# A change to a kernel

A Trainium2 kernel in raw Bass. Each change is traced through the code before it is run; then its result is given, and at the end why.

## The inputs

From the reference program:

~~~python
kernel_name = 'mk_early_fusion_d1_tok_img1024_r4_2d6fa3'
~~~

The reference program's inputs, by name, type and shape:

~~~text
x: float32 [16, 3, 96, 96]
txt: float32 [16, 77, 256]
L0_tok_ln1_g: float32 [768]
L0_tok_ln1_b: float32 [768]
L0_tok_W_proj: float32 [768, 256]
L0_tok_b_proj: float32 [256]
L0_tok_ln2_g: float32 [256]
L0_tok_ln2_b: float32 [256]
L0_tok_cls_token: float32 [1, 1, 256]
L0_tok_pos_emb: float32 [1, 37, 256]
L0_attn_W_dq: float32 [128, 256]
L0_attn_W_uq: float32 [256, 128]
L0_attn_W_dkv: float32 [128, 256]
L0_attn_W_uk: float32 [256, 128]
L0_attn_W_uv: float32 [256, 128]
L0_attn_W_o: float32 [256, 256]
L0_ffn_Wg: float32 [8, 256, 256]
L0_ffn_Wu: float32 [8, 256, 256]
L0_ffn_Wd: float32 [8, 256, 256]
L0_ffn_Wr: float32 [256, 8]
L0_ffn_temperature: float32 [1]
~~~

## The kernel

This version passes the check below. Parts that the changes do not touch are left out, as marked.

~~~python
from contextlib import ExitStack
import concourse.bass as bass
from concourse import mybir
F32 = mybir.dt.float32
F32R = mybir.dt.float32r
BF16 = mybir.dt.bfloat16
I32 = mybir.dt.int32
ALU = mybir.AluOpType
ACT = mybir.ActivationFunctionType
AX = mybir.AxisListType
NI = 16
NPATCH = 36
NTXT = 77
T = 1 + NPATCH + NTXT
C = 256
KT = C // 128
PD = 768
PT = PD // 128
G = NI // 2
GP = 2 * NPATCH
TG = 2 * T
NC = NI // 4
TC = 4 * T
NH = 16
HS = C // NH
L = 128
NPAIR = NH // 2
NE = 8
EW = 6 * C
# ... lines 30 to 32 left out
REP = 4
AW = 3 * C + 2 * NPAIR * 128
LEAD = 8
# ... lines 36 to 38 left out
def settle(eng, past):
    eng.sem_inc(past, 1)
class Steps:
    def __init__(self, eng, sem, start=0):
        self.eng, self.sem, self.start, self.n = eng, sem, start, 0
# ... lines 44 to 51 left out
def three_pass(pe, out, whi, wlo, xhi, xlo, first, last):
    pe.matmul(out, whi, xhi, start=first, stop=False)
    pe.matmul(out, wlo, xhi, start=False, stop=False)
    return pe.matmul(out, whi, xlo, start=False, stop=last)
def build(nc, patches, txt, by_column, W_proj, by_row, pos_emb, first_token, attn_weights, expert_weights,
          Wr, temperature, out):
    wscratch = nc.dram_tensor("routing_rows", (NI, NE, T), F32, kind="Internal").ap()
    with ExitStack() as ctx:
        def sb(where, name, shape, dt=F32):
            return where.enter_context(nc.sbuf_tensor(name, shape, dt))
        def sem(name):
            return ctx.enter_context(nc.semaphore(name))
        def psum(name, width):
            return ctx.enter_context(nc.psum_tensor(name, [128, width], F32))
        ring = [psum(f"ring{i}", 1024) for i in range(2)]
        trans = psum("trans", 512)
        proj_a = psum("proj_a", 512)
        proj_b = psum("proj_b", 512)
        psY = psum("psY", 512)
        h = sb(ctx, "h", [T, NI, C])
        wh = sb(ctx, "expert_w_hi", [128, NE * EW], F32R)
        ident = sb(ctx, "ident", [128, 128])
        ident_b = sb(ctx, "ident_b", [128, 128], BF16)
        stats = sb(ctx, "stats", [128, 4, 12])
        mv = sb(ctx, "mv", [128, NI + G, 2])
        rstd = sb(ctx, "rstd", [128, NI + G])
        offset = sb(ctx, "offset", [128, NI + G])
        nt = sb(ctx, "newton", [128, 2, NI + G])
        early = ExitStack()
        praw = sb(early, "praw", [GP, G, PD])
        z = sb(early, "z", [GP, G, C])
        raw = sb(early, "raw", [128, 8 * C])
        aT = sb(early, "aT", [128, KT, C])
        early.close()
        wl = sb(ctx, "expert_w_lo", [128, NE * EW], F32R)
        upto_attention = ExitStack()
        stage = sb(upto_attention, "stage", [128, EW])
# ... lines 89 to 123 left out
        x2n = [sb(ctx, f"x2n{b}", [T, 2, C]) for b in range(2)]
        x2h = sb(ctx, "x2h", [128, KT, NI * T], F32R)
        x2l = sb(ctx, "x2l", [128, KT, NI * T], F32R)
        wr_raw = sb(ctx, "wr_raw", [128, KT, NE])
        wrh = sb(ctx, "wrh", [128, KT, 128], F32R)
        wrl = sb(ctx, "wrl", [128, KT, 128], F32R)
        temp = sb(ctx, "temp", [128, 2])
        lgT = sb(ctx, "lgT", [NE, TC])
# ... lines 132 to 135 left out
        wrow = [sb(ctx, f"wrow{b}", [1, TC]) for b in range(2)]
        wb = [sb(ctx, f"wb{b}", [128, TC]) for b in range(2)]
        sg = [sb(ctx, f"sg{m}", [128, TC]) for m in range(2)]
        wu = [sb(ctx, f"wu{m}", [128, TC]) for m in range(2)]
        hf = [sb(ctx, f"hf{m}", [128, TC]) for m in range(2)]
        hh = [sb(ctx, f"hh{b}", [128, 2, TC], F32R) for b in range(2)]
        hl = [sb(ctx, f"hl{b}", [128, 2, TC], F32R) for b in range(2)]
        oT = sb(ctx, "oT", [128, 2, TC])
        res = sb(ctx, "res", [T, 4, C])
# ... lines 145 to 175 left out
        sp_past = sem("sp_past")
        pool_past = sem("pool_past")
        act_past = sem("act_past")
        tiles_set = sem("tiles_set")
        xn_ready = sem("xn_ready")
# ... lines 181 to 189 left out
        qkl_ready = sem("qkl_ready")
        v_ready = sem("v_ready")
# ... lines 192 to 194 left out
        m_ps = sem("m_ps")
        mh_ready = sem("mh_ready")
        ml_ready = sem("ml_ready")
        mdiag_ready = sem("mdiag_ready")
        st_ps = sem("st_ps")
        exp_done = sem("exp_done")
        pv_done = sem("pv_done")
        rden_ready = sem("rden_ready")
        y_done = sem("y_done")
        y_added = sem("y_added")
        stage_in = sem("stage_in")
        wh_ready = sem("wh_ready")
        wl_ready = sem("wl_ready")
        wr_in = sem("wr_in")
# ... lines 209 to 215 stand in the diff
        x2h_ready = sem("x2h_ready")
        x2l_ready = sem("x2l_ready")
        lgT_ps = sem("lgT_ps")
        lgT_ready = sem("lgT_ready")
        lg_ps = sem("lg_ps")
        lg_ready = sem("lg_ready")
        route_exp = sem("route_exp")
# ... lines 223 to 227 left out
        wrow_in = [sem(f"wrow_in{b}") for b in range(2)]
        wb_ready = sem("wb_ready")
        gu_ps = sem("gu_ps")
        sg_ready = sem("sg_ready")
        wu_ready = sem("wu_ready")
        hf_ready = sem("hf_ready")
        hh_ready = sem("hh_ready")
        hl_ready = sem("hl_ready")
        down_done = sem("down_done")
# ... lines 237 to 253 left out
        def heads_of(x):
            return x.rearrange("p (h d) -> p h d", d=HS).unsqueeze(2).to_broadcast([128, NH, REP, HS])
        raw_dkvT, raw_dqT, raw_uqT, raw_dq, raw_uk, raw_uv = (raw[:, j * C:(j + 1) * C] for j in range(6))
        raw_o = raw[:, 6 * C:8 * C]
        def expert_w(w, e, part, k, m):
# ... lines 259 to 265 stand in the diff
        def over_groups(eng, body):
            with eng.Fori(0, G // 2 - 1) as i:
                for b in range(2):
                    body(2 * i + b, b, True, True)
            body(G - 2, 0, True, False)
            body(G - 1, 1, False, False)
        def proj_bank(s):
            return (proj_b, proj_a)[s % 2]
# ... lines 274 to 276 left out
        def _(sp):
            for led in leading:
                sp.sem_inc(led, LEAD)
            def patches_in(i):
                sp.dma_start(praw[:, 4 * i:4 * i + 4, :],
                             patches[4 * i:4 * i + 4].rearrange("g p d -> p g d")).then_inc(patch_in[i], 16)
            patches_in(0)
            sp.dma_start(raw[:, :], attn_weights).then_inc(attw_in, 16)
            sp.dma_start(column[:, :], by_column).then_inc(emb_w_in, 16)
            sp.dma_start(wproj[:, :, :], W_proj.rearrange("(k p) n -> p k n", p=128)).then_inc(emb_w_in, 16)
            patches_in(1)
            sp.dma_start(rows[:, :, :].rearrange("p a c -> p (a c)"), by_row.partition_broadcast(GP)).then_inc(emb_w_in, 16)
            sp.dma_start(pos[0:NPATCH, :], pos_emb[0, 1:, :]).then_inc(emb_w_in, 16)
            sp.dma_start(pos[NPATCH:GP, :], pos_emb[0, 1:, :]).then_inc(emb_w_in, 16)
            sp.dma_start(cls[0:1, 0:2, :].rearrange("p a c -> p (a c)"), first_token).then_inc(cls_in, 16)
            for i in range(2):
                sp.dma_start(h[1 + NPATCH:T, 8 * i:8 * i + 8, :],
                             txt[8 * i:8 * i + 8].rearrange("b t c -> t b c")).then_inc(text_in, 16)
            sp.wait_ge(cls_made, 1)
            sp.dma_start(h[0:1, :, :], cls[0:1, 2:3, :].to_broadcast([1, NI, C])).then_inc(cls_put, 16)
            with sp.Fori(0, G // 2) as i:
                for b in range(2):
                    sp.wait_ge(emb_ready, LEAD + 2 * i + b + 1)
                    settle(sp, sp_past)
                    for m in range(2):
                        sp.dma_start(h[1:1 + NPATCH, bass.ds(4 * i + 2 * b + m, 1), :],
                                     emb[b][m * NPATCH:(m + 1) * NPATCH, :].unsqueeze(1)
                                     ).then_inc(emb_put[b], 16)
            with sp.Fori(0, NE) as e:
                sp.wait_ge(wl_ready, LEAD + e)
                settle(sp, sp_past)
                sp.dma_start(stage[:, :].unsqueeze(1), expert_weights[:, bass.ds(e, 1), :]).then_inc(stage_in, 16)
            sp.wait_ge(y_added, LEAD + NI)
            sp.wait_ge(wl_ready, LEAD + NE)
            sp.dma_start(wr_raw[:, :, :], Wr.rearrange("(k p) n -> p k n", p=128)).then_inc(wr_in, 16)
            sp.dma_start(temp[:, 0:1], temperature.partition_broadcast(128)).then_inc(wr_in, 16)
# ... lines 313 to 333 stand in the diff
            pool.memset(ident[:, :], 1.0).then_inc(ones_set, 1)
            pool.memset(ident_b[:, :], 1.0).then_inc(ones_set, 1)
            pool.memset(causal[:, :, :], 0.0).then_inc(ones_set, 1)
            pool.memset(causal_t[:, :, :], 0.0).then_inc(ones_set, 1)
            pool.memset(pick[:, :, :].bitcast(F32), 1.0).then_inc(ones_set, 1)
            pool.wait_ge(ones_set, 5)
            for t in (ident, ident_b):
# ... lines 341 to 357 left out
            pool.tensor_tensor(attw_l[:, 0:2 * C], raw[:, 0:2 * C], attw_h[:, 0:2 * C].bitcast(F32),
                               ALU.subtract).then_inc(attw_ready, 1)
            pool.tensor_tensor(repeated(attw_l, 0), heads_of(raw_uqT), repeated(attw_h, 0).bitcast(F32),
                               ALU.subtract).then_inc(attw_ready, 1)
            pool.wait_ge(emb_w_in, 16 * 5)
            pool.tensor_tensor(posb[:, :], pos[:, :], rows[:, 2, :], ALU.add).then_inc(posb_ready, 1)
            pool.wait_ge(posb_ready, 1)
            with pool.Fori(0, G // 2) as i:
                for b in range(2):
                    pool.wait_ge(zg_ready, 2 * i + b + 1)
# ... lines 368 to 383 stand in the diff
                for e in range(NE):
                    n = NE * c + e
                    pool.wait_ge(wrow_in[e % 2], 16 * (4 * c + e // 2 + 1))
                    if e >= 2:
                        pool.wait_ge(wu_ready, LEAD + 2 * n - 2)
                    else:
                        pool.wait_ge(wu_ready, LEAD + 2 * NE * c)
                    settle(pool, pool_past)
                    pool.partition_broadcast(wb[e % 2][:, :], wrow[e % 2][0:1, :]).then_inc(wb_ready, 1)
                    for m in range(2):
                        pool.wait_ge(sg_ready, LEAD + 2 * n + m + 1)
                        pool.wait_ge(wu_ready, LEAD + 2 * n + m + 1)
                        if e >= 1:
                            pool.wait_ge(hl_ready, LEAD + 2 * n + m - 1)
                        else:
                            pool.wait_ge(hl_ready, LEAD + 2 * n)
                        pool.tensor_tensor(hf[m][:, :], sg[m][:, :], wu[m][:, :], ALU.mult).then_inc(hf_ready, 1)
        @block.scalar
        def _(act):
            def norm(dst, src, at):
                w = src.shape[0]
                at = bass.ds(at, 1)
                return act.activation(dst, src[:, at, :].rearrange("p a c -> p (a c)"), ACT.Identity,
                                      scale=rstd[0:w, at], bias=offset[0:w, at])
            act.wait_ge(attw_in, 16)
            act.copy(attw_h[:, 0:2 * C], raw[:, 0:2 * C]).then_inc(attw3_hi, 1)
            act.copy(repeated(attw_h, 0), heads_of(raw_uqT)).then_inc(attw3_hi, 1)
            act.wait_ge(aT_ps, 1)
            act.mul(aT[:, :, :].rearrange("p k n -> p (k n)"), ring[0][:, 0:512], HS ** -0.5).then_inc(aT_ready, 1)
            act.wait_ge(kv_ps, 1)
            act.copy(repeated(attw_h, 1), heads_of(ring[0][:, 512:512 + C])).then_inc(attw_hi, 1)
            act.copy(veff(attw_h), ring[0][:, 512 + C:1024]).then_inc(attw_hi, 1)
            for half in range(2):
                act.wait_ge(ln1_ready, half + 1)
                for b in range(4):
                    act.wait_ge(pnT_ps, LEAD + 4 * half + b - 3)
                    norm(pn[b][:, :], praw, 4 * half + b).then_inc(pn_ready, 1)
            act.wait_ge(ln_ready, 1)
            act.wait_ge(pnT_ps, LEAD + G)
            act.wait_ge(emb_ps, LEAD + G)
            def normalised(g):
                act.wait_ge(xt_ps, LEAD + g)
                settle(act, act_past)
                for m in range(2):
                    norm(xn[:, m, :], h, 2 * g + m).then_inc(xn_ready, 1)
            def high_x(g):
                act.wait_ge(xt_ps, LEAD + g + 1)
                act.wait_ge(cd_ps, LEAD + g)
                act.copy(xh[:, :, :], trans[:, 0:2 * TG].rearrange("p (k t) -> p k t", k=KT)).then_inc(xh_ready, 1)
            def high_latents(g):
                act.wait_ge(cd_ps, LEAD + g + 1)
                act.wait_ge(v_ps, LEAD + g)
                act.copy(cdh[:, :, :], proj_a[:, 0:2 * TG].rearrange("p (k t) -> p k t", k=2)).then_inc(cdh_ready, 1)
            def high_qk(g, b, s):
# ... lines 438 to 440 left out
                act.copy(stacked(b, s), proj_bank(s)[:, 0:2 * TG].rearrange("p (k t) -> p k t", k=2)).then_inc(qkh_ready, 1)
            def values_out(g, b):
                act.wait_ge(v_ps, LEAD + g + 1)
                act.wait_ge(pv_done, LEAD + 4 * (g - 1))
                act.copy(vals[b][:, :, :, 0:HS], proj_b[0:T, 0:2 * C].rearrange("p (m h d) -> p m h d", m=2, h=NH)).then_inc(v_ready, 1)
            def high_maxima(g):
                act.wait_ge(m_ps, LEAD + g + 1)
                act.wait_ge(mdiag_ready, LEAD + g)
                act.copy(mrow[:, :], trans[:, 0:T]).then_inc(mh_ready, 1)
            def exponentials(g, u):
                act.wait_ge(st_ps, LEAD + 4 * g + u + 1)
                act.wait_ge(pv_done, LEAD + 4 * g + u - 1)
                act.activation(probs[u % 2][:, :, :, :].rearrange("k a j q -> k a (j q)"),
                               ring[u % 2][0:T, :].rearrange("p (a x) -> p a x", a=2)[:, :, 0:4 * T],
                               ACT.Exp).then_inc(exp_done, 1)
            def group(g, b, ahead, further):
# ... lines 457 to 480 left out
                settle(act, act_past)
                act.copy(wh[:, bass.ds(g * EW, EW)], stage[:, :]).then_inc(wh_ready, 1)
# ... lines 483 to 489 left out
            high_x(1)
            high_latents(1)
            act.wait_ge(ln_ready, 2)
            high_qk(1, 1, 0)
            over_groups(act, group)
# ... lines 495 to 525 stand in the diff
            act.activation(rt[:, 4, :], rt[:, 3, :], ACT.Exp, scale=-1.0 / 0.1).then_inc(route_exp, 1)
            act.activation(rt[:, 5, :], rt[:, 3, :], ACT.Exp, scale=-1.0 / 0.3).then_inc(route_exp, 1)
            act.wait_ge(wT_ps, 1)
            act.copy(wT[:, :], psY[:, 256:256 + T]).then_inc(wT_ready, 1)
            with act.Fori(0, NC) as c:
                for e in range(NE):
                    n = NE * c + e
                    act.wait_ge(hf_ready, LEAD + 2 * n)
                    for m in range(2):
                        act.wait_ge(gu_ps, 2 * n + m + 1)
                        act.activation(sg[m][:, :], ring[m][:, 0:TC], ACT.Silu).then_inc(sg_ready, 1)
                    act.wait_ge(down_done, LEAD + (n - 1 if e else n))
                    for m in range(2):
                        act.wait_ge(hf_ready, LEAD + 2 * n + m + 1)
                        act.copy(hh[e % 2][:, m, :], hf[m][:, :]).then_inc(hh_ready, 1)
                act.wait_ge(down_done, LEAD + NE * c + NE)
                act.wait_ge(o_ps, LEAD + c)
                act.copy(oT[:, 0, :], trans[:, 0:TC]).then_inc(oT_ready0, 1)
        @block.vector
        def _(dve):
            step = Steps(dve, dve_step)
# ... lines 547 to 554 left out
            def rsqrt(width, first, n):
                at = slice(first, first + n)
                v, yy, t = nt[0:width, 0, at], rstd[0:width, at], nt[0:width, 1, at]
                step.join()
                step.then(dve.tensor_scalar(v, mv[0:width, at, 1:2].rearrange("p a c -> p (a c)"), EPS, None, ALU.add))
                step.then(dve.tensor_scalar(yy.bitcast(I32), v.bitcast(I32), -0.5, RSQRT_SEED, ALU.mult, ALU.add))
                for _ in range(3):
                    step.then(dve.tensor_tensor(t, yy, yy, ALU.mult))
                    step.then(dve.scalar_tensor_tensor(t, t, -0.5, v, ALU.mult, ALU.mult))
                    step.then(dve.scalar_tensor_tensor(yy, t, 1.5, yy, ALU.add, ALU.mult))
                step.then(dve.scalar_tensor_tensor(offset[0:width, at], mv[0:width, at, 0:1].rearrange("p a c -> p (a c)"),
                                                   -1.0, yy, ALU.mult, ALU.mult))
            def token_moments(half, ready):
                for i in (2 * half, 2 * half + 1):
                    step.join()
                    moments(range(4 * i, 4 * i + 4), lambda j, q: h[:, 4 * i + j, :], T, 1)
                rsqrt(T, 8 * half, 8)
                dve.sem_inc(ready, 1)
            for i in range(2):
# ... lines 574 to 579 left out
                dve.sem_inc(ln1_ready, 1)
            dve.wait_ge(attw_hi, 2)
            dve.tensor_tensor(repeated(attw_l, 1), heads_of(ring[0][:, 512:512 + C]), repeated(attw_h, 1).bitcast(F32),
                              ALU.subtract).then_inc(attw_ready, 1)
# ... lines 584 to 632 left out
            dve.wait_ge(emb_ps, LEAD + G)
            def low_x(g):
                dve.wait_ge(xh_ready, g + 1)
                dve.tensor_tensor(xl[:, :, :], trans[:, 0:2 * TG].rearrange("p (k t) -> p k t", k=KT),
                                  xh[:, :, :].bitcast(F32), ALU.subtract).then_inc(xl_ready, 1)
            def low_latents(g):
                dve.wait_ge(cdh_ready, g + 1)
                dve.tensor_tensor(cdl[:, :, :], proj_a[:, 0:2 * TG].rearrange("p (k t) -> p k t", k=2),
                                  cdh[:, :, :].bitcast(F32), ALU.subtract).then_inc(cdl_ready, 1)
            def low_qk(g, b, s):
                dve.wait_ge(qkh_ready, 8 * g + s + 1)
                at = 2 * PT + s // 4
                dve.scalar_tensor_tensor(stacked(b, s), stacked(b, s).bitcast(F32), column[:, at:at + 1],
                                         proj_bank(s)[:, 0:2 * TG].rearrange("p (k t) -> p k t", k=2),
                                         ALU.mult, ALU.add).then_inc(qkl_ready, 1)
            def maximum(g, u):
                m, half = u // 2, u % 2
                if u == 0:
                    dve.wait_ge(m_ps, LEAD + g)
# ... lines 652 to 656 left out
            def low_maxima(g):
                dve.wait_ge(mh_ready, g + 1)
                for at in (0, 64):
                    dve.tensor_tensor(mrow[at + 32:at + 64, :], trans[at:at + 32, 0:T],
                                      mrow[at:at + 32, :].bitcast(F32), ALU.subtract).then_inc(ml_ready, 1)
                dve.wait_ge(ml_ready, LEAD + 2 * g + 2)
                dve.wait_ge(st_ps, LEAD + 4 * g)
                dve.tensor_tensor(mdiag[:, :, :], mrow[:, :].bitcast(F32).unsqueeze(1).to_broadcast([128, 4, T]),
                                  column[:, 2 * PT + 2:2 * PT + 6].unsqueeze(2).to_broadcast([128, 4, T]),
                                  ALU.mult).then_inc(mdiag_ready, 1)
            def divide(g, m):
                dve.wait_ge(pv_done, LEAD + 4 * g + 2 * m + 2)
                heads = psY[0:T, 0:NH * (HS + 1)].rearrange("p (h d) -> p h d", h=NH)
                dve.reciprocal(rden[:, m, :], heads[:, :, HS:HS + 1].rearrange("p h d -> p (h d)")).then_inc(rden_ready, 1)
                dve.wait_ge(rden_ready, 2 * g + m + 1)
                dve.wait_ge(y_added, LEAD + 2 * g + m - 1)
                dve.tensor_tensor(y[:, m, :].rearrange("p (h d) -> p h d", h=NH), heads[:, :, 0:HS],
                                  rden[:, m, :].unsqueeze(2).to_broadcast([T, NH, HS]), ALU.mult).then_inc(y_done, 1)
            def group(g, b, ahead, further):
# ... lines 676 to 684 left out
                if further:
                    low_x(g + 2)
                    low_latents(g + 2)
                if ahead:
                    maximum(g + 1, 0)
# ... lines 690 to 695 stand in the diff
                low_qk(0, 0, s)
            low_x(1)
            low_latents(1)
            for b in range(2):
                dve.wait_ge(emb_put[b], LEAD + 128)
            token_moments(1, ln_ready)
            for b in range(2):
                dve.memset(vals[b][:, :, :, HS:HS + 1], 1.0).then_inc(tiles_set, 1)
            dve.memset(mx[:, :], 0.0).then_inc(tiles_set, 1)
            dve.wait_ge(tiles_set, 3)
# ... lines 706 to 725 stand in the diff
            def by_image(k):
# ... lines 727 to 733 stand in the diff
            step.then(dve.reciprocal(grid(2), grid(1)))
            step.then(dve.tensor_scalar(grid(7), grid(2), -GOLDEN_CENTER, None, ALU.add))
            dve.scalar_tensor_tensor(grid(3), grid(7), -1.0, grid(7), ALU.mult, ALU.max).then_inc(dist_ready, 1)
            step.then(dve.tensor_scalar(grid(6), grid(2), GOLDEN_LOWER, None, ALU.is_ge))
            step.then(dve.scalar_tensor_tensor(grid(6), grid(2), GOLDEN_UPPER, grid(6), ALU.is_le, ALU.mult))
            dve.wait_ge(route_exp, 3)
            step.then(dve.tensor_tensor(grid(4), grid(4), grid(6), ALU.mult))
            step.then(dve.tensor_reduce(rs[:, 0, :], by_image(4), AX.X, ALU.add))
            step(dve.tensor_scalar(rs[:, 1, :], rs[:, 0, :], 1e-8, None, ALU.is_lt))
            step(dve.tensor_scalar(rs[:, 2, :], rs[:, 0, :], 1e-8, None, ALU.is_ge))
            dve.wait_ge(descend_set, NE)
            step.then(dve.tensor_copy(grid(7), grid(5)))
            for k in (8, 9):
                step.then(dve.tensor_reduce(rs[:, 3, :], by_image(7), AX.X, ALU.max))
                step.then(dve.tensor_tensor(by_image(k), by_image(7), spread(3), ALU.is_equal))
                step.then(dve.tensor_tensor(by_image(k), by_image(k), descend[:, :, :], ALU.mult))
                step.then(dve.tensor_reduce(rs[:, 3, :], by_image(k), AX.X, ALU.max))
                step.then(dve.tensor_tensor(by_image(k), by_image(k), spread(3), ALU.is_equal))
                step.then(dve.scalar_tensor_tensor(grid(7), grid(k), -4.0, grid(7), ALU.mult, ALU.add))
            step.then(dve.tensor_tensor(grid(8), grid(8), grid(9), ALU.add))
            step.then(dve.tensor_tensor(grid(5), grid(5), grid(8), ALU.mult))
            def normalise(k):
                step.then(dve.tensor_reduce(rs[:, 3, :], by_image(k), AX.X, ALU.add))
                step.then(dve.tensor_scalar(rs[:, 3, :], rs[:, 3, :], 1e-8, None, ALU.max))
                step.then(dve.reciprocal(rs[:, 3, :], rs[:, 3, :]))
                return dve.tensor_tensor(by_image(k), by_image(k), spread(3), ALU.mult)
            step.then(normalise(5))
            step.then(dve.tensor_tensor(by_image(5), by_image(5), spread(1), ALU.mult))
            step.then(dve.tensor_tensor(by_image(4), by_image(4), spread(2), ALU.mult))
            step.then(dve.tensor_tensor(grid(4), grid(4), grid(5), ALU.add))
            normalise(4).then_inc(route_done, 1)
            with dve.Fori(0, NC) as c:
                for e in range(NE):
                    n = NE * c + e
                    dve.wait_ge(wb_ready, LEAD + n + 1)
                    for m in range(2):
                        dve.wait_ge(gu_ps, 2 * n + m + 1)
                        dve.tensor_tensor(wu[m][:, :], ring[m][:, 512:512 + TC], wb[e % 2][:, :], ALU.mult).then_inc(wu_ready, 1)
                    for m in range(2):
                        dve.wait_ge(hh_ready, 2 * n + m + 1)
                        dve.tensor_tensor(hl[e % 2][:, m, :], hf[m][:, :], hh[e % 2][:, m, :].bitcast(F32),
                                          ALU.subtract).then_inc(hl_ready, 1)
                dve.wait_ge(down_done, LEAD + NE * c + NE)
                dve.wait_ge(o_ps, LEAD + c)
                dve.tensor_copy(oT[:, 1, :], proj_a[:, 0:TC]).then_inc(oT_ready1, 1)
                dve.wait_ge(o_ps, LEAD + c + 1)
                dve.wait_ge(out_sent, LEAD + 16 * c)
                for half, ps in enumerate((proj_b, psY)):
                    dve.tensor_tensor(res[:, 2 * half:2 * half + 2, :], h[:, bass.ds(4 * c + 2 * half, 2), :],
                                      ps[0:T, :].rearrange("p (i n) -> p i n", i=2), ALU.add).then_inc(res_ready, 1)
        @block.tensor
        def _(pe):
            pe.wait_ge(attw_in, 16)
            for m in range(KT):
                last = pe.matmul(ring[0][:, m * C:(m + 1) * C], raw_uqT[:, m * 128:(m + 1) * 128],
                                 raw_dq, start=True, stop=True)
            last.then_inc(aT_ps, 1)
            pe.wait_ge(aT_ready, 1)
            for at, w, x in ((512, raw_uk, aT[:, :, :].rearrange("p k n -> p (k n)")), (512 + C, raw_uv, raw_o)):
                for k in range(KT):
                    last = pe.matmul(ring[0][:, at:at + C], w[:, k * L:(k + 1) * L], x[:, k * C:(k + 1) * C], start=(k == 0), stop=(k == KT - 1))
            last.then_inc(kv_ps, 1)
            pe.wait_ge(ident_ready, 4)
            pe.wait_ge(emb_w_in, 16 * 5)
            def patch_transposes(g, k):
                pe.wait_ge(pn_ready, g + 1)
                pe.wait_ge(zs_ready, LEAD + g - 1)
                for n in range(PT):
                    last = pe.transpose((trans, proj_a)[k % 2][:, n * GP:(n + 1) * GP], pn[k][:, n * 128:(n + 1) * 128],
                                        ident[0:GP, 0:GP])
                last.then_inc(pnT_ps, 1)
            def embed(g, k):
                pe.wait_ge(zT_ready, g + 1)
                pe.wait_ge(z_ready, LEAD + g - 1)
                for n in range(PT):
                    last = pe.matmul((proj_b, psY)[k % 2][0:GP, 0:C], zT[k % 2][:, n, :], wproj[:, n, :],
                                     start=(n == 0), stop=(n == PT - 1))
                last.then_inc(emb_ps, 1)
# ... lines 812 to 818 left out
            pe.wait_ge(z_ready, LEAD + G)
            pe.wait_ge(pick_ready, 8)
            def tokens_transposed(g):
                pe.wait_ge(xn_ready, 2 * g + 2)
                pe.wait_ge(ml_ready, LEAD + 2 * (g - 1))
                for m in range(2):
                    for k in range(KT):
                        last = pe.transpose(trans[:, k * TG + m * T:k * TG + (m + 1) * T],
                                            xn[:, m, k * 128:(k + 1) * 128], ident[0:T, 0:T])
                last.then_inc(xt_ps, 1)
            def latents(g, j):
                if j == 0:
                    pe.wait_ge(xh_ready, g + 1)
                    pe.wait_ge(xl_ready, g + 1)
                    pe.wait_ge(qkl_ready, LEAD + 8 * g)
                w = (dkv, dq)[j]
                for k in range(KT):
                    last = three_pass(pe, proj_a[:, j * TG:(j + 1) * TG], w(attw_h, k), w(attw_l, k),
                                      xh[:, k, :], xl[:, k, :], k == 0, k == KT - 1)
                if j == 1:
                    last.then_inc(cd_ps, 1)
            def project_qk(g, s):
                if s == 0:
                    pe.wait_ge(cdh_ready, g + 1)
                    pe.wait_ge(cdl_ready, g + 1)
                    pe.wait_ge(v_ready, LEAD + g)
# ... lines 845 to 847 left out
                for k in range(2):
                    w = (attw_h, attw_l)
                    last = three_pass(pe, proj_bank(s)[:, k * TG:(k + 1) * TG],
# ... lines 851 to 853 left out
            def project_v(g):
                pe.wait_ge(qkl_ready, LEAD + 8 * g + 7)
                for m in range(2):
# ... lines 857 to 860 left out
                    last = pe.matmul(o, cl, veff(attw_h), start=False, stop=True)
                last.then_inc(v_ps, 1)
            def score(g, b, u, q_first):
                m, half = u // 2, u % 2
# ... lines 865 to 868 left out
                for j in range(4):
                    for par in range(2):
# ... lines 871 to 874 left out
                        last = pe.matmul(o, w, x, start=False, stop=(q_first and j == 3), skip_group_check=True)
                if not q_first:
                    if u == 0:
                        pe.wait_ge(mdiag_ready, LEAD + g + 1)
                    for par in range(2):
                        last = pe.matmul(ring[u % 2][0:T, par * 512:par * 512 + 4 * T], pick[64 * par:64 * par + 64, u, :],
# ... lines 881 to 900 left out
            def weighted(g, b, u, part):
                m, half = u // 2, u % 2
                if part == 0:
                    pe.wait_ge(tiles_set, 3)
                    pe.wait_ge(exp_done, LEAD + 4 * g + u + 1)
                    if u == 0:
                        pe.wait_ge(v_ready, LEAD + g + 1)
                    if half == 0:
                        pe.wait_ge(y_done, LEAD + 2 * g + m)
                for j in range(2 * part, 2 * part + 2):
                    for par in range(2):
                        head = 2 * (4 * half + j) + par
                        last = pe.matmul(psY[0:T, head * (HS + 1):(head + 1) * (HS + 1)], probs[u % 2][:, par, j, :],
                                         vals[b][:, m, head, :], start=True, stop=True)
                if part == 1:
                    last.then_inc(pv_done, 1)
# ... lines 917 to 958 left out
                project_qk(0, s)
            project_v(0)
            tokens_transposed(1)
            latents(1, 0)
            latents(1, 1)
# ... lines 964 to 993 stand in the diff
                for m in range(2):
                    pe.wait_ge(sg_ready, LEAD + (2 * n + m - 1 if e else 2 * n))
                    pe.wait_ge(wu_ready, LEAD + (2 * n + m - 1 if e else 2 * n))
                    for part in range(2):
                        for k in range(KT):
                            last = three_pass(pe, ring[m][:, part * 512:part * 512 + TC], expert_w(wh, e, part, k, m),
                                              expert_w(wl, e, part, k, m), x2h[:, k, at], x2l[:, k, at],
                                              k == 0, k == KT - 1)
                    last.then_inc(gu_ps, 1)
            def down(c, e):
                n = NE * c + e
                if e == 0:
                    pe.wait_ge(oT_ready0, LEAD + c)
                    pe.wait_ge(oT_ready1, LEAD + c)
                pe.wait_ge(hh_ready, 2 * n + 2)
                pe.wait_ge(hl_ready, LEAD + 2 * n + 2)
                for m in range(2):
                    for k in range(2):
                        last = three_pass(pe, (trans, proj_a)[m][:, 0:TC], expert_w(wh, e, 2, k, m),
                                          expert_w(wl, e, 2, k, m), hh[e % 2][:, k, :], hl[e % 2][:, k, :],
# ... lines 1014 to 1025 stand in the diff
                for m in range(4):
                    for k in range(2):
                        last = pe.transpose((proj_b, psY)[m // 2][0:T, (m % 2) * C + k * 128:(m % 2) * C + (k + 1) * 128],
                                            oT[:, k, m * T:(m + 1) * T], ident[:, :])
                last.then_inc(o_ps, 1)
            gate_up(0, 0)
# ... lines 1032 to 1037 stand in the diff
def kernel(x, txt, L0_tok_ln1_g, L0_tok_ln1_b, L0_tok_W_proj, L0_tok_b_proj, L0_tok_ln2_g, L0_tok_ln2_b,
           L0_tok_cls_token, L0_tok_pos_emb, L0_attn_W_dq, L0_attn_W_uq, L0_attn_W_dkv, L0_attn_W_uk,
           L0_attn_W_uv, L0_attn_W_o, L0_ffn_Wg, L0_ffn_Wu, L0_ffn_Wd, L0_ffn_Wr, L0_ffn_temperature):
    import numpy as np
    import concourse.bacc as bacc
    from concourse.bass_utils import run_bass_kernel_spmd
    patches = np.asarray(x).reshape(NI, 3, 6, 16, 6, 16).transpose(0, 2, 4, 3, 5, 1).reshape(G, GP, PD)
# ... lines 1045 to 1048 left out
    copy = np.arange(128) // HS % REP
    low = -np.stack([copy >= 2, copy % 2 == 1], 1).astype(np.float32)
# ... lines 1051 to 1074 left out
~~~

## The check

Each version is built for the chip and then run in the instruction-level simulator with its race detector on. The run must end, and the outputs must be finite and agree with the reference within bounds. A version can fail by a data race, a semaphore race, a deadlock, NaN or inf, wrong values, a read of memory that it has not written, or a refusal by the build. The simulator fills memory that was never written with NaN and refuses most reads of bytes that still belong to an earlier tile. The race detector takes semaphore waits and drains, with what follows from them, as order. Queue order serves between TensorE's matmuls and transposes, except in the row-tile case below; on another engine it does not order a compute instruction's write after an earlier compute instruction's read, whatever the distance. It also counts as data races, when nothing orders them, two engines on one PSUM bank and 32-partition quadrant, reads included; two matmuls from different row tiles of one tiling mode into one bank and quadrant; and two Pool instructions in which different Q7 cores both read or both write the same 16 partitions, the cores being counted from each operand's start partition. A wait on an engine's compute instruction covers its earlier compute instructions. Most reads of SBUF or PSUM bytes last written under another tensor's name are refused, padding included.

## Change 1, to the kernel above

~~~diff
--- before.py
+++ after.py
@@ -209,7 +209,8 @@
         wr_cleared = sem("wr_cleared")
         wrh_ready = sem("wrh_ready")
         wr_ready = sem("wr_ready")
-        ln3_stat = sem("ln3_stat")
+        stat3_ready = sem("stat3_ready")
+        mv3_ready = sem("mv3_ready")
         ln3_ready = sem("ln3_ready")
         x2n_ready = sem("x2n_ready")
         x2t_ps = sem("x2t_ps")
@@ -259,7 +260,7 @@
             at = e * EW + part * KT * C + k * C + m * 128
             return w[:, at:at + 128]
         leading = [zs_ready, emb_ps, z_ready, emb_ready, pnT_ps, *emb_put, xt_ps, cd_ps, v_ps, st_ps, pv_done,
-                      ml_ready, mdiag_ready, qkl_ready, v_ready, exp_done, y_done, m_ps, y_added, wl_ready, x2t_ps, x2l_ready,
+                      ml_ready, mdiag_ready, qkl_ready, v_ready, exp_done, y_done, m_ps, y_added, wl_ready, mv3_ready, lg_ps, lgT_ready, x2t_ps, x2l_ready,
                       wb_ready, wu_ready, hl_ready, sg_ready, hf_ready, down_done, o_ps, out_sent, oT_ready0,
                       oT_ready1, res_ready]
         block = ctx.enter_context(nc.Block())
@@ -313,21 +314,29 @@
             sp.wait_ge(wT_ready, 1)
             sp.dma_start(wscratch.rearrange("i e t -> (i e) t"), wT[:, :]).then_inc(wT_out, 16)
             sp.wait_ge(wT_out, 16)
-            with sp.Fori(0, NC) as c:
-                for e in range(NE):
-                    if e >= 2:
-                        sp.wait_ge(wb_ready, LEAD + NE * c + e - 1)
-                        settle(sp, sp_past)
-                    else:
-                        sp.wait_ge(wb_ready, LEAD + NE * c)
-                        settle(sp, sp_past)
-                    sp.dma_start(wrow[e % 2][0:1, :].rearrange("p (i t) -> p i t", t=T),
-                                 wscratch.rearrange("(c i) e t -> e c i t", i=4)[e, bass.ds(c, 1), :, :]
-                                 ).then_inc(wrow_in[e % 2], 16)
+            def row_in(c, e):
+                sp.wait_ge(wb_ready, LEAD + NE * c + e - 1)
+                settle(sp, sp_past)
+                at = slice(c, c + 1) if isinstance(c, int) else bass.ds(c, 1)
+                sp.dma_start(wrow[e % 2][0:1, :].rearrange("p (i t) -> p i t", t=T),
+                             wscratch.rearrange("(c i) e t -> e c i t", i=4)[e, at, :, :]
+                             ).then_inc(wrow_in[e % 2], 16)
+            def rows_and_results(c, last):
+                for e in range(2, NE):
+                    row_in(c, e)
+                if not last:
+                    row_in(c + 1, 0)
+                    row_in(c + 1, 1)
                 sp.wait_ge(res_ready, LEAD + 2 * c + 2)
                 settle(sp, sp_past)
-                sp.dma_start(out.rearrange("(c i) t n -> t c i n", i=4)[:, bass.ds(c, 1), :, :],
+                at = slice(c, c + 1) if isinstance(c, int) else bass.ds(c, 1)
+                sp.dma_start(out.rearrange("(c i) t n -> t c i n", i=4)[:, at, :, :],
                              res[:, :, :].unsqueeze(1)).then_inc(out_sent, 16)
+            row_in(0, 0)
+            row_in(0, 1)
+            with sp.Fori(0, NC - 1) as c:
+                rows_and_results(c, False)
+            rows_and_results(NC - 1, True)
             sp.wait_ge(out_sent, LEAD + 16 * NC)
         @block.gpsimd
         def _(pool):
@@ -368,16 +377,20 @@
                     pool.wait_ge(emb_put[b], LEAD + 32 * i)
                     pool.tensor_tensor(emb[b][:, :], zg[b][:, :], posb[:, :], ALU.add).then_inc(emb_ready, 1)
             def group(g, b, ahead, further):
-                pool.wait_ge(wh_ready, g + 1)
-                settle(pool, pool_past)
-                pool.tensor_tensor(wl[:, bass.ds(g * EW, EW)], stage[:, :],
-                                   wh[:, bass.ds(g * EW, EW)].bitcast(F32), ALU.subtract).then_inc(wl_ready, 1)
                 for m in range(2):
                     pool.wait_ge(y_done, LEAD + 2 * g + m + 1)
                     settle(pool, pool_past)
                     row = h[:, bass.ds(2 * g + m, 1), :].rearrange("p a c -> p (a c)")
                     pool.tensor_tensor(row, row, y[:, m, :], ALU.add).then_inc(y_added, 1)
+                pool.wait_ge(wh_ready, g + 1)
+                settle(pool, pool_past)
+                pool.tensor_tensor(wl[:, bass.ds(g * EW, EW)], stage[:, :],
+                                   wh[:, bass.ds(g * EW, EW)].bitcast(F32), ALU.subtract).then_inc(wl_ready, 1)
             over_groups(pool, group)
+            pool.wait_ge(y_added, LEAD + NI)
+            pool.wait_ge(ln3_ready, 1)
+            pool.memset(wrh[:, :, :].bitcast(F32), 0.0).then_inc(wr_cleared, 1)
+            pool.memset(wrl[:, :, :].bitcast(F32), 0.0).then_inc(wr_cleared, 1)
             for e in range(NE):
                 pool.memset(descend[:, :, e:e + 1], float(NE - e)).then_inc(descend_set, 1)
             with pool.Fori(0, NC) as c:
@@ -495,31 +508,31 @@
             act.wait_ge(wr_in, 32)
             act.wait_ge(wr_cleared, 2)
             act.copy(wrh[:, :, 0:NE], wr_raw[:, :, :]).then_inc(wrh_ready, 1)
-            act.wait_ge(ln3_ready, 2)
+            act.wait_ge(ln3_ready, 1)
             def x2_norm(g, b):
                 act.wait_ge(x2t_ps, LEAD + g - 1)
                 settle(act, act_past)
-                for m in range(2):
-                    norm(x2n[b][:, m, :], h, 2 * g + m).then_inc(x2n_ready, 1)
+                norm(x2n[b][:, 0, :], h, 2 * g).then_inc(x2n_ready, 1)
             def x2_high(g, b):
                 act.wait_ge(x2t_ps, LEAD + g + 1)
                 settle(act, act_past)
                 act.copy(x2h[:, :, bass.ds(g * TG, TG)],
                          (trans, proj_a)[b][:, 0:2 * TG].rearrange("p (k t) -> p k t", k=KT)).then_inc(x2h_ready, 1)
+            def logits_out(c):
+                act.wait_ge(lgT_ps, c + 1)
+                act.wait_ge(lg_ps, LEAD + c)
+                act.copy(lgT[:, :], proj_b[0:NE, 0:TC]).then_inc(lgT_ready, 1)
             x2_norm(0, 0)
-            with act.Fori(0, G // 2 - 1) as i:
-                x2_norm(2 * i + 1, 1)
-                x2_high(2 * i, 0)
-                x2_norm(2 * i + 2, 0)
-                x2_high(2 * i + 1, 1)
-            x2_norm(G - 1, 1)
+            x2_norm(1, 1)
+            with act.Fori(0, NC - 1) as c:
+                x2_high(2 * c, 0)
+                x2_norm(2 * c + 2, 0)
+                x2_high(2 * c + 1, 1)
+                x2_norm(2 * c + 3, 1)
+                logits_out(c)
             x2_high(G - 2, 0)
             x2_high(G - 1, 1)
-            for c in range(NC):
-                act.wait_ge(lgT_ps, c + 1)
-                if c:
-                    act.wait_ge(lg_ps, c)
-                act.copy(lgT[:, :], proj_b[0:NE, 0:TC]).then_inc(lgT_ready, 1)
+            logits_out(NC - 1)
             act.wait_ge(lg_ready, 1)
             act.activation(rt[:, 1, :], rt[:, 0, :], ACT.Exp, scale=-1.0).then_inc(route_exp, 1)
             act.wait_ge(dist_ready, 1)
@@ -690,6 +703,14 @@
                 if further:
                     low_qk(g + 2, b, 0)
                 divide(g, 1)
+                for m in range(2):
+                    n = 2 * g + m
+                    at = bass.ds(n, 1)
+                    dve.wait_ge(y_added, LEAD + n + 1)
+                    dve.wait_ge(mv3_ready, LEAD + n - 1)
+                    dve.bn_stats(stats[0:T, m, 0:6], h[:, at, :].rearrange("p a c -> p (a c)")).then_inc(stat3_ready, 1)
+                    dve.wait_ge(stat3_ready, n + 1)
+                    dve.bn_aggr(mv[0:T, at, :].rearrange("p a c -> p (a c)"), stats[0:T, m, 0:6]).then_inc(mv3_ready, 1)
             low_x(0)
             low_latents(0)
             for s in range(8):
@@ -706,20 +727,32 @@
             maximum(0, 0)
             low_qk(1, 1, 0)
             over_groups(dve, group)
-            dve.wait_ge(y_added, LEAD + NI)
-            token_moments(0, ln3_ready)
-            token_moments(1, ln3_ready)
-            dve.memset(wrh[:, :, :].bitcast(F32), 0.0).then_inc(wr_cleared, 1)
-            dve.memset(wrl[:, :, :].bitcast(F32), 0.0).then_inc(wr_cleared, 1)
+            dve.wait_ge(mv3_ready, LEAD + NI)
+            dve.wait_ge(xn_ready, NI)
+            rsqrt(T, 0, NI)
+            dve.sem_inc(ln3_ready, 1)
             dve.wait_ge(wr_cleared, 2)
             dve.wait_ge(wrh_ready, 1)
             dve.tensor_tensor(wrl[:, :, 0:NE], wr_raw[:, :, :], wrh[:, :, 0:NE].bitcast(F32), ALU.subtract).then_inc(wr_ready, 1)
-            with dve.Fori(0, G // 2) as i:
-                for b in range(2):
-                    dve.wait_ge(x2h_ready, 2 * i + b + 1)
-                    at = bass.ds((2 * i + b) * TG, TG)
-                    dve.tensor_tensor(x2l[:, :, at], (trans, proj_a)[b][:, 0:2 * TG].rearrange("p (k t) -> p k t", k=KT),
-                                      x2h[:, :, at].bitcast(F32), ALU.subtract).then_inc(x2l_ready, 1)
+            def x2_norm(g, b):
+                at = bass.ds(2 * g + 1, 1)
+                dve.wait_ge(x2t_ps, LEAD + g - 1)
+                dve.tensor_scalar(x2n[b][:, 1, :], h[:, at, :].rearrange("p a c -> p (a c)"), rstd[0:T, at], offset[0:T, at],
+                                  ALU.mult, ALU.add).then_inc(x2n_ready, 1)
+            def x2_low(g, b):
+                dve.wait_ge(x2h_ready, g + 1)
+                at = bass.ds(g * TG, TG)
+                dve.tensor_tensor(x2l[:, :, at], (trans, proj_a)[b][:, 0:2 * TG].rearrange("p (k t) -> p k t", k=KT),
+                                  x2h[:, :, at].bitcast(F32), ALU.subtract).then_inc(x2l_ready, 1)
+            x2_norm(0, 0)
+            x2_norm(1, 1)
+            with dve.Fori(0, NC - 1) as c:
+                x2_low(2 * c, 0)
+                x2_norm(2 * c + 2, 0)
+                x2_low(2 * c + 1, 1)
+                x2_norm(2 * c + 3, 1)
+            x2_low(G - 2, 0)
+            x2_low(G - 1, 1)
             step.then(dve.reciprocal(temp[:, 1:2], temp[:, 0:1]))
             def grid(k):
                 return rt[:, k, :]
@@ -727,7 +760,7 @@
                 return rt[:, k, :].rearrange("p (i e) -> p i e", e=NE)
             def spread(k):
                 return rs[:, k, :].unsqueeze(2).to_broadcast([T, NI, NE])
-            dve.wait_ge(lg_ps, NC)
+            dve.wait_ge(lg_ps, LEAD + NC)
             dve.tensor_scalar(grid(0), psY[0:T, 0:NI * NE], temp[0:T, 1:2], None, ALU.mult).then_inc(lg_ready, 1)
             dve.wait_ge(route_exp, 1)
             step.then(dve.tensor_scalar(grid(1), grid(1), 1.0, None, ALU.add))
@@ -964,30 +997,36 @@
             scores(0, 0, 0)
             project_qk(1, 0)
             over_groups(pe, group)
-            with pe.Fori(0, G // 2) as i:
-                for b in range(2):
-                    pe.wait_ge(x2n_ready, 4 * i + 2 * b + 2)
-                    pe.wait_ge(x2l_ready, LEAD + 2 * i)
-                    for m in range(2):
-                        for k in range(KT):
-                            last = pe.transpose((trans, proj_a)[b][:, k * TG + m * T:k * TG + (m + 1) * T],
-                                                x2n[b][:, m, k * 128:(k + 1) * 128], ident[0:T, 0:T])
-                    last.then_inc(x2t_ps, 1)
-            pe.wait_ge(wr_ready, 1)
-            pe.wait_ge(x2l_ready, LEAD + G)
-            for c in range(NC):
-                if c:
-                    pe.wait_ge(lgT_ready, c)
-                at = slice(c * TC, (c + 1) * TC)
+            def x2_transposed(g, b):
+                pe.wait_ge(x2n_ready, 2 * g + 2)
+                pe.wait_ge(x2l_ready, LEAD + g - 1)
+                for m in range(2):
+                    for k in range(KT):
+                        last = pe.transpose((trans, proj_a)[b][:, k * TG + m * T:k * TG + (m + 1) * T],
+                                            x2n[b][:, m, k * 128:(k + 1) * 128], ident[0:T, 0:T])
+                last.then_inc(x2t_ps, 1)
+            def route(c):
+                pe.wait_ge(x2l_ready, LEAD + 2 * c + 2)
+                pe.wait_ge(lgT_ready, LEAD + c)
+                at = slice(c * TC, (c + 1) * TC) if isinstance(c, int) else bass.ds(c * TC, TC)
                 for k in range(KT):
                     last = three_pass(pe, proj_b[:, 0:TC], wrh[:, k, :], wrl[:, k, :], x2h[:, k, at], x2l[:, k, at],
                                       k == 0, k == KT - 1)
                 last.then_inc(lgT_ps, 1)
-                pe.wait_ge(lgT_ready, c + 1)
+                pe.wait_ge(lgT_ready, LEAD + c + 1)
                 for m in range(4):
-                    at = (4 * c + m) * NE
-                    last = pe.transpose(psY[0:T, at:at + NE], lgT[:, m * T:(m + 1) * T], ident[0:NE, 0:NE])
+                    to = psY[0:T, 0:NI * NE].rearrange("p (i e) -> p i e", e=NE)
+                    at = slice(4 * c + m, 4 * c + m + 1) if isinstance(c, int) else bass.ds(4 * c + m, 1)
+                    last = pe.transpose(to[:, at, :].rearrange("p a e -> p (a e)"), lgT[:, m * T:(m + 1) * T], ident[0:NE, 0:NE])
                 last.then_inc(lg_ps, 1)
+            x2_transposed(0, 0)
+            x2_transposed(1, 1)
+            pe.wait_ge(wr_ready, 1)
+            with pe.Fori(0, NC - 1) as c:
+                x2_transposed(2 * c + 2, 0)
+                x2_transposed(2 * c + 3, 1)
+                route(c)
+            route(NC - 1)
             def gate_up(c, e):
                 n = NE * c + e
                 at = slice(c * TC, (c + 1) * TC) if isinstance(c, int) else bass.ds(c * TC, TC)
@@ -1014,12 +1053,15 @@
                                           e == 0 and k == 0, e == NE - 1 and k == 1)
                 last.then_inc(down_done, 1)
             def chunk(c, last_chunk):
-                for e in range(NE):
+                down(c, 0)
+                for e in range(1, NE):
                     if e < NE - 1:
                         gate_up(c, e + 1)
                     elif not last_chunk:
                         gate_up(c + 1, 0)
                     down(c, e)
+                if not last_chunk:
+                    gate_up(c + 1, 1)
                 pe.wait_ge(oT_ready0, LEAD + c + 1)
                 pe.wait_ge(oT_ready1, LEAD + c + 1)
                 pe.wait_ge(res_ready, LEAD + 2 * c)
@@ -1032,6 +1074,7 @@
             pe.wait_ge(route_done, 1)
             pe.transpose(psY[:, 256:256 + T], rt[:, 4, :], ident[0:T, 0:T]).then_inc(wT_ps, 1)
             pe.wait_ge(wT_ready, 1)
+            gate_up(0, 1)
             with pe.Fori(0, NC - 1) as c:
                 chunk(c, False)
             chunk(NC - 1, True)
~~~

### Trace

1. Hunks in order.
- `ln3_stat` goes; `stat3_ready` and `mv3_ready` arrive.
- `leading` gains `mv3_ready`, `lg_ps` and `lgT_ready` (start 8).
- SP: `row_in` and `rows_and_results`, with the next chunk's rows 0 and 1 fetched early.
- Pool: the `y_added` adds now precede the `wl` subtraction; it also takes over the memsets of `wrh` and `wrl`.
- ACT: `x2_norm` writes only `x2n[b][:, 0, :]`; `logits_out` joins the loop.
- DVE: per-image moments inside `group`; one `rsqrt(T, 0, NI)`; `x2_norm` for `x2n[b][:, 1, :]`.
- `lg_ps` wait shifted by LEAD.
- PE: `x2_transposed` and `route` interleaved.
- PE: `gate_up` runs two experts ahead, across the chunk end.

2. Moments: are the stats slots safe? Slot m is rewritten at image n after `mv3_ready >= LEAD + n - 1`. At n=0 that is 7, met by the start; at n=2 it is 9, so image 0's aggregate is done; at n=15 it is 22, so image 13's is done. The aggregate waits `stat3_ready >= n + 1`, and the read of `h` waits `y_added >= LEAD + n + 1`. Older readers of `stats` lie before the `rsqrt` of `token_moments`, which opens with `step.join()`; the body of `Steps` is left out.

3. `rsqrt(T, 0, NI)` overwrites `rstd` and `offset`, which ACT's norm of `xn` reads. `dve.wait_ge(xn_ready, NI)` asks for 16, and 8 groups of 2 give 16. `mv3_ready >= LEAD + 16` covers the moments. Closed by these two lines.

4. Pool's reorder: does group g cycle? `y_done` for g comes from `divide`; Pool's add leads to `y_added`, which DVE awaits at the group end. Before that Pool needs `wh_ready >= g` from the preceding group's `wl`, which ACT gives from its own group g-1. SP reloads `stage` after `wl_ready >= LEAD + e`. No cycle shows in the printed lines.

5. `wrh` path: Pool clears after `ln3_ready >= 1`; ACT waits `wr_cleared` 2 and copies; DVE waits `wrh_ready` and writes `wrl`. DVE increments `ln3_ready` before its own `wr_cleared` wait, so this chain ends.

6. `x2n_ready` now has two producers: ACT for plane 0 and DVE for plane 1. Can PE's `pe.wait_ge(x2n_ready, 2 * g + 2)` at g=0 be met by the wrong pair? The threshold is 2. ACT runs `x2_norm(0, 0)`, then `x2_norm(1, 1)`. The second waits only `x2t_ps >= LEAD + 0` = 8, met by SP's initial increment. So ACT alone can give 2 while DVE has not written `x2n[0][:, 1, :]`. DVE alone can give 2 likewise, since its second norm also waits for 8.

7. Does another wait separate them? ACT's norms follow `ln3_ready >= 1` and the `wrh` copy. DVE's first norm follows `wrh_ready >= 1` and the `wrl` subtraction. Neither queue waits for the other's first norm. PE's other wait is `x2l_ready >= LEAD - 1`, met at once. Thus the pairs ACT+ACT, ACT+DVE and DVE+DVE all meet the wait, and ACT's second increment is unordered with it. This is a semaphore race in structure on any timing. With the wrong pair PE would also read unfinished bytes of plane 1.

8. Later trips: g=1 asks 4. Norms for group 2 wait `x2t_ps >= LEAD + 1`. ACT's third norm can arrive before DVE's second, after transpose 0: ACT 3 plus DVE 1 is 4, so plane 1 of group 1 is equally unguarded. The fault recurs.

9. `route`: `proj_b` is rewritten after `lgT_ready >= LEAD + c`, `lgT` after `lg_ps >= LEAD + c`. At c=0 both are 8. At c=3, `x2l_ready >= LEAD + 8` equals all eight groups. Bank `trans` is reused for g=2 after `x2l_ready >= LEAD + 1`, and low follows high, so ACT has also finished.

10. SP rows: c=0, e=2 waits `wb_ready >= LEAD + 1`; row (1,0) waits `LEAD + 7`, meaning expert 6, last user of slot 0, is broadcast. Row (0,0) waits 7. `wrow_in` order stays even/odd, and Pool's `16 * (4 * c + e // 2 + 1)` still matches.

11. `gate_up(0, 1)`: n=1, m=0 waits `wu_ready >= LEAD + 1`, which expert 0 provides. In the chunk end `gate_up(c + 1, 1)` at c=0 has n=9 and waits `wu_ready >= LEAD + 17`. Chunk 0 gives only 16 wu increments. DVE's seventeenth follows its tail, which holds `dve.wait_ge(o_ps, LEAD + c + 1)` = 9. PE increments `o_ps` for chunk 0 only after this `gate_up`. PE waits for DVE and DVE for PE: a certain deadlock, if the run gets there.

12. Ranking: both faults are structural and on every schedule. The `x2n_ready` race stands at the routing transposes, well before the expert loop, and the race detector needs no unlucky timing to see it. The deadlock comes at the end of chunk 0. The forecast is a semaphore race on `x2n_ready`, with the hang as the alternative if the detector lets that wait by.

Verdict before the run: it fails with a semaphore race (chance of passing: 2 in 100).

### Result

The version failed with a semaphore race.

~~~text
SemaphoreRace: PE (I-3797) waits for semaphore $172 x2n_ready >= 2, which can be met by Activation (I-1119) (incremented it to 1), Activation (I-1122) (incremented it to 2) and also by DVE (I-2309) (incremented it to 3), DVE (I-2311) (incremented it to 4): on hardware the wait may pass after either.
~~~

## Trying a fix

Step 6 found it: Activation's increments to 1 and 2 are plane 0 of groups 0 and 1, DVE's to 3 and 4 plane 1, and PE's `x2n_ready >= 2` cannot distinguish them. Each producer needs its own count. Step 11's deadlock is mended too: `gate_up(c + 1, 1)` moves behind `o_ps`.

~~~diff
--- before.py
+++ after.py
@@ -214,4 +214,5 @@
         ln3_ready = sem("ln3_ready")
         x2n_ready = sem("x2n_ready")
+        x2m_ready = sem("x2m_ready")
         x2t_ps = sem("x2t_ps")
         x2h_ready = sem("x2h_ready")
@@ -739,5 +740,5 @@
                 dve.wait_ge(x2t_ps, LEAD + g - 1)
                 dve.tensor_scalar(x2n[b][:, 1, :], h[:, at, :].rearrange("p a c -> p (a c)"), rstd[0:T, at], offset[0:T, at],
-                                  ALU.mult, ALU.add).then_inc(x2n_ready, 1)
+                                  ALU.mult, ALU.add).then_inc(x2m_ready, 1)
             def x2_low(g, b):
                 dve.wait_ge(x2h_ready, g + 1)
@@ -999,5 +1000,6 @@
             over_groups(pe, group)
             def x2_transposed(g, b):
-                pe.wait_ge(x2n_ready, 2 * g + 2)
+                pe.wait_ge(x2n_ready, g + 1)
+                pe.wait_ge(x2m_ready, g + 1)
                 pe.wait_ge(x2l_ready, LEAD + g - 1)
                 for m in range(2):
@@ -1061,6 +1063,4 @@
                         gate_up(c + 1, 0)
                     down(c, e)
-                if not last_chunk:
-                    gate_up(c + 1, 1)
                 pe.wait_ge(oT_ready0, LEAD + c + 1)
                 pe.wait_ge(oT_ready1, LEAD + c + 1)
@@ -1071,4 +1071,6 @@
                                             oT[:, k, m * T:(m + 1) * T], ident[:, :])
                 last.then_inc(o_ps, 1)
+                if not last_chunk:
+                    gate_up(c + 1, 1)
             gate_up(0, 0)
             pe.wait_ge(route_done, 1)
~~~

Each plane now has one producer and one count, so `g + 1` on both covers both planes of group g. With `o_ps` given first, DVE can finish its tail and supply the seventeenth `wu_ready` increment; PE's order becomes that of the passing kernel. The patch takes one more semaphore. The main doubt is a race in the rewritten routing or over reused bytes whose last users stand in left-out lines; the printed waits appear to cover these. Chance of passing: 82 in 100.

The patched version passed the check.

The run confirms the patched version as a whole, though not on a chip; neither hunk group was run alone, so the hang's mending rests on the counts. A later increment of either count may still come before PE's wait passes, but it is ordered after the ones that the wait counts, so it is harmless. Moving `gate_up(c + 1, 1)` takes back that one part of the change: the order of PE's expert loop is again the old one, while the rest of the change stays. To keep the call ahead of the chunk's closing transposes, DVE's first `wu` products of the next chunk could go before `dve.wait_ge(o_ps, LEAD + c + 1)`.

## Why change 1 failed

The message names increments of two engines that can each meet the one wait. An increment that a wait does not count is safe when it is ordered after the wait or after the increments that the wait counts. ACT's second increment is ordered neither after PE's wait nor after DVE's first increment. Before the change ACT wrote both planes, so one in-order producer made the count mean both. A chip would be harmed too: the Trainium skill's architecture overview says engines run in parallel and synchronise only through semaphores, so PE could transpose plane 1 before DVE writes it (not run).

The trace in hindsight. Step 6 decided the race: threshold 2, and both second norms free at 8. The result settles its question.

Step 11's hang was never reached by a run, but its numbers hold: `gate_up(c + 1, 1)` at c = 0 has n = 9 and needs `wu_ready` at LEAD + 17, chunk 0 gives 16, and DVE's next waits behind `o_ps` at 9. The patched version does not have it: the call now stands after `last.then_inc(o_ps, 1)`.

Step 2 leaned on the unprinted body of `Steps`, and step 4 only on printed lines of a partly omitted `group`.

To carry over. When work that fed one counting semaphore is divided between two engines, check whether any mix of increments other than the intended one can reach the consumer's threshold: those of one engine alone, as at group 0, or three of one and one of the other, as at group 1. An increment that the wait does not count is harmless when it is ordered after the wait or after the counted ones. When a producer is moved ahead across a loop end, check that its waits can be met by what the other engine does before its own tail wait.
